# A change to a kernel

A Trainium2 kernel in raw Bass. Each change is traced through the code before it is run; then its result is given, and at the end why.

## The inputs

From the reference program:

~~~python
kernel_name = 'mk_seq_preln_d1_jaxref_r8_34a9e8'
~~~

The reference program's inputs, by name, type and shape:

~~~text
L0_attn_x: float32 [4, 1024, 128]
L0_attn_ln1_g: float32 [128]
L0_attn_ln1_b: float32 [128]
L0_attn_ln2_g: float32 [128]
L0_attn_ln2_b: float32 [128]
L0_attn_Wqkv: float32 [128, 384]
L0_attn_Wo: float32 [128, 128]
L0_attn_W1: float32 [128, 512]
L0_attn_b1: float32 [512]
L0_attn_W2: float32 [512, 128]
L0_attn_b2: float32 [128]
L0_ffn_Wq: float32 [128, 128]
L0_ffn_bq: float32 [128]
L0_ffn_Wk: float32 [128, 128]
L0_ffn_bk: float32 [128]
L0_ffn_Wv: float32 [128, 128]
L0_ffn_bv: float32 [128]
L0_ffn_Wo: float32 [128, 128]
L0_ffn_bo: float32 [128]
L0_ffn_Wg: float32 [128, 8]
L0_ffn_bg: float32 [8]
L0_ffn_W1: float32 [8, 128, 512]
L0_ffn_b1: float32 [8, 512]
L0_ffn_W2: float32 [8, 512, 128]
L0_ffn_b2: float32 [8, 128]
L0_ffn_g1: float32 [128]
L0_ffn_be1: float32 [128]
L0_ffn_g2: float32 [128]
L0_ffn_be2: float32 [128]
~~~

## The kernel

This version passes the check below. Parts that the changes do not touch are left out, as marked.

~~~python
from contextlib import ExitStack
import numpy as np
import concourse.bass as bass
from concourse import mybir
F32 = mybir.dt.float32
BF16 = mybir.dt.bfloat16
U32 = mybir.dt.uint32
ALU = mybir.AluOpType
ACT = mybir.ActivationFunctionType
AX = mybir.AxisListType
P = 128
B, S, D = 4, 1024, 128
H, DH = 16, 8
E, FF = 8, 512
FC = FF // P
HG = 4
NG = B * H // HG
NQT = S // P
G = 512
GT = G // P
HALVES = S // G
T = B * S
EPS = 1e-5
SCALE = float(DH) ** -0.5
LOW = -3.0e38
Q_SLOTS = (0, 0, 1, 1, 0, 2)
K_SLOTS = (0, 1, 0, 1, 2, 0)
NS = len(Q_SLOTS)
KS = NS * DH
M0 = 2 * KS
NRING = 8
QB = 3
def at_start(i):
    return isinstance(i, int) and i == 0
def attention_plan(causal):
    chunks = []
    for qt in range(NQT):
        for kh in range(HALVES):
            width = min(G, (qt + 1) * P - kh * G) if causal else G
            if width <= 0:
                continue
            masked = causal and kh == qt // GT
            for pair in range(2):
                for par in range(2):
                    chunks.append((qt, pair, par, kh, width, masked))
    steps = []
    for qh in range(HALVES):
        n = (qh + 1) * GT if causal else NQT
        for kt in range(n):
            diagonal = causal and kt >= qh * GT
            steps.append((qh, kt, (kt - qh * GT) * P if diagonal else 0, diagonal, kt == 0, kt == n - 1))
    order, c = [], 0
    lead = 8
    def some(upto):
        nonlocal c
        while c < min(upto, len(chunks)):
            order.append(("chunk", c))
            c += 1
    some(lead)
    for k, step in enumerate(steps):
        for pair in range(2):
            order.append(("unit", 2 * k + pair))
            some(lead + (2 * k + pair + 1) * (len(chunks) - lead) // (2 * len(steps)))
        if k:
            order.append(("values", k - 1))
    some(len(chunks))
    order.append(("values", len(steps) - 1))
    return chunks, steps, order
def build(nc, t, out):
    with ExitStack() as ctx:
        def sb(name, shape, dt=F32):
            return ctx.enter_context(nc.sbuf_tensor(name, shape, dt))
        def sem(name):
            return ctx.enter_context(nc.semaphore(name))
        dram = {}
        for n in (1, 2):
            for qk in "qk":
                dram[f"{qk}{n}"] = nc.dram_tensor(f"{qk}_slots{n}", [NG, 2, NS * DH, 2 * S], BF16, kind="Internal").ap()
            dram[f"o{n}"] = nc.dram_tensor(f"heads_out{n}", [NG, P, S], F32, kind="Internal").ap()
        x_ln_d = nc.dram_tensor("x_ln_d", [T, D], F32, kind="Internal").ap()
        x_mid_d = nc.dram_tensor("x_mid_d", [T, D], F32, kind="Internal").ap()
        z_d = nc.dram_tensor("z_d", [T, D], F32, kind="Internal").ap()
        x_in = t["x"].rearrange("b s d -> (b s) d")
        x_out = out.rearrange("b s d -> (b s) d")
        def tokens(dram_ap, b, half):
            return dram_ap[bass.ds(b * S + half * G, G), :].rearrange("(t p) d -> p t d", p=P)
        ident = sb("ident", [P, P])
        ident_b = sb("ident_b", [P, P], BF16)
        later_keys = sb("later_keys", [P, P], BF16)
# ... lines 90 to 135 left out
        q_rows = [[rows_work[:, QB + 2 * i + par, :].rearrange("p (l s) -> p l s", l=2) for par in range(2)]
                  for i in range(QB)]
# ... lines 138 to 147 left out
        max_T = sb("max_T", [HG * 3, S], BF16)
        o_sums = sb("o_sums", [P, HALVES, G])
        banks03 = ctx.enter_context(nc.psum_tensor("banks03", [P, 4, G], F32))
        bank = [banks03[:, i, :] for i in range(4)]
        bank += [ctx.enter_context(nc.psum_tensor(f"bank{i}", [P, G], F32))[:, :] for i in range(4, 8)]
# ... lines 153 to 155 left out
        def barrier(eng, n):
            eng.drain().then_inc(phase, 1)
            eng.wait_ge(phase, 5 * n)
        def carry_wait(dve):
            dve.memset(carrier[:, :], 0.0)
        class Norm:
            def __init__(self, name, slot):
                self.done = sem(name)
                self.slot = slot
            def statistics(self, dve, n, src):
                i = self.slot
                if n is not None:
# ... lines 168 to 176 left out
            def root(self, pool, n):
                i = self.slot
                pool.wait_ge(self.done, 5 * n + 2)
                pool.tensor_tensor(ve[:, i, :], mv[:, i, :, 1], eps_col[:, :], ALU.add).then_inc(self.done, 1)
                pool.wait_ge(self.done, 5 * n + 3)
                pool.tensor_tensor(rstd[:, i, :], ve[:, i, :], minus_half[:, :], ALU.pow).then_inc(self.done, 1)
            def apply(self, dve, n, dst, src):
                i = self.slot
                dve.wait_ge(self.done, 5 * n + 4)
                for g in range(GT):
                    last = dve.tensor_scalar(dst[:, g, :], src[:, g, :], mv[:, i, g, 0:1], rstd[:, i, g:g + 1],
                                             ALU.subtract, ALU.mult)
                last.then_inc(self.done, 1)
        class Project:
            def __init__(self, a):
                self.a = a
                names = ("zT", "hT", "qk", "v", "v_kept", "products", "rot", "high", "rest", "middle", "low", "stored")
                self.s = {x: sem(f"project{a}_{x}") for x in names}
            def pe(self, pe, n, z, z_sem, z_value):
                s, a = self.s, self.a
                pe.wait_ge(z_sem, z_value)
                pe.wait_ge(s["hT"], n)
                for g in range(GT):
                    last = pe.transpose(bank[5][:, g * P:(g + 1) * P], z[:, g, :], ident[:, :])
                last.then_inc(s["zT"], 1)
                pe.wait_ge(s["hT"], n + 1)
                pe.wait_ge(s["products"], n)
                for i in range(4):
                    last = pe.matmul(bank[i], w_qk[a][:, i, :], hT[:, :], start=True, stop=True)
                last.then_inc(s["qk"], 1)
                pe.wait_ge(s["v_kept"], n)
                for g in range(GT):
                    o = bank[4][:, g * P:(g + 1) * P]
                    last = pe.matmul(o, hT[:, g * P:(g + 1) * P], w_v[a][:, :], start=True, stop=(a == 1))
                    if a == 2:
                        last = pe.matmul(o, ones_row[:, :], rows[:, 0, :], start=False, stop=True)
                last.then_inc(s["v"], 1)
            def dve(self, dve, n, half):
                s, a = self.s, self.a
                dve.wait_ge(s["zT"], n + 1)
                dve.wait_ge(s["v"], n)
                if a == 1:
                    dve.tensor_scalar(hT[:, :], bank[5], cols1[:, 0:1], cols1[:, 1:2], ALU.mult, ALU.add).then_inc(s["hT"], 1)
                else:
                    dve.tensor_copy(hT[:, :], bank[5]).then_inc(s["hT"], 1)
                dve.wait_ge(s["qk"], n + 1)
                dve.wait_ge(s["rot"], n)
                for i in range(4):
                    to = (t_cos, t_sin)[i % 2][:, i // 2, :]
                    table = rope[a][:, i % 2, half * G:(half + 1) * G]
                    if a == 1:
                        last = dve.tensor_tensor(to, bank[i], table, ALU.mult)
                    else:
                        last = dve.scalar_tensor_tensor(to, bank[i], b_qk[:, i:i + 1], table, ALU.add, ALU.mult)
                last.then_inc(s["products"], 1)
                dve.wait_ge(s["products"], n + 1)
                dve.wait_ge(s["rest"], n)
                dve.tensor_tensor(rot[:, :, :], t_cos[:, :, :], t_sin[:, :, :], ALU.add).then_inc(s["rot"], 1)
                dve.wait_ge(s["high"], n + 1)
                dve.wait_ge(s["low"], n)
                dve.tensor_tensor(rest[:, :, :], rot[:, :, :], parts[:, 0, :, :], ALU.subtract).then_inc(s["rest"], 1)
                dve.wait_ge(s["middle"], n + 1)
                dve.tensor_tensor(parts[:, 2, :, :], rest[:, :, :], parts[:, 1, :, :], ALU.subtract).then_inc(s["low"], 1)
            def act(self, act, n, b, half):
                s = self.s
                act.wait_ge(s["rot"], n + 1)
                act.wait_ge(s["stored"], n * N_STORES)
                act.activation(parts[:, 0, :, :], rot[:, :, :], ACT.Copy).then_inc(s["high"], 1)
                act.wait_ge(s["v"], n + 1)
                to = v_all[:, bass.ts(b, S)].rearrange("p (h k c) -> p k h c", h=H // HG, k=NQT)
                act.activation(to[:, half * GT:(half + 1) * GT, :, :],
                               bank[4].rearrange("p (k h c) -> p k h c", k=GT, h=H // HG), ACT.Copy).then_inc(s["v_kept"], 1)
                act.wait_ge(s["rest"], n + 1)
                act.activation(parts[:, 1, :, :], rest[:, :, :], ACT.Copy).then_inc(s["middle"], 1)
            def sp(self, sp, n, b, half):
                s, a = self.s, self.a
                for part, ready in ((0, "high"), (1, "middle"), (2, "low")):
                    sp.wait_ge(s[ready], n + 1)
                    for qk, slots in enumerate((Q_SLOTS, K_SLOTS)):
                        for slot in range(NS):
                            if slots[slot] != part:
                                continue
                            d = dram["qk"[qk] + str(a)][bass.ts(b, H // HG), :, slot * DH:(slot + 1) * DH, :]
                            d = d.rearrange("g r d (l s) -> g r (d l) s", l=2)
                            for hg in range(H // HG):
                                sp.dma_start(d[hg, :, :, half * G:(half + 1) * G],
                                             parts[hg * 32:(hg + 1) * 32, part, qk, :]).then_inc(s["stored"], 16)
        N_STORES = 2 * NS * (H // HG) * 16
        proj = {a: Project(a) for a in (1, 2)}
        class Attention:
            def __init__(self, a):
                self.a = a
                self.causal = a == 1
                self.chunks, self.steps, self.order = attention_plan(self.causal)
                self.nc, self.ns, self.nu = len(self.chunks), len(self.steps), 2 * len(self.steps)
                names = ("v_in", "chunk", "chunk_max", "maxima", "max_T", "max_out", "max_in",
                         "scores", "exps", "values", "sums", "ready", "cleared")
                self.s = {x: sem(f"attend{a}_{x}") for x in names}
                self.rows_in = [sem(f"attend{a}_rows_in{i}") for i in range(QB)]
                self.out = [sem(f"attend{a}_out{i}") for i in range(HALVES)]
            def load(self, sp, i, buf):
                for tile, name in ((q_rows, "q"), (k_rows, "k")):
                    for par in range(2):
                        src = dram[f"{name}{self.a}"][bass.ds(i, 1), par, :, :].rearrange("o r s -> (o r) s")
                        to = tile[buf] if name == "k" else tile[buf][par]
                        sp.dma_start(to[par * KS:(par + 1) * KS, :, :].rearrange("p l s -> p (l s)"), src).then_inc(self.rows_in[buf], 16)
            def sp_maxima(self, sp, i, buf):
                sp.wait_ge(self.s["max_out"], i + 1)
                for j in range(HG):
                    pair, par = divmod(j, 2)
                    sp.dma_start(q_rows[buf][par][M0:M0 + 3, pair, :],
                                 max_T[3 * j:3 * j + 3, :]).then_inc(self.s["max_in"], 16)
            def sp(self, sp):
                sp.wait_ge(self.s["ready"], 1)
                for i in range(QB):
                    self.load(sp, i, i)
                self.sp_maxima(sp, 0, 0)
                def iteration(i, k, load):
                    self.sp_maxima(sp, i + 1, (k + 1) % QB)
                    if load:
                        sp.wait_ge(self.s["scores"], (i + 1) * self.nu)
                        self.load(sp, i + QB, k % QB)
                with sp.Fori(0, (NG - QB - 1) // QB) as r:
                    for k in range(QB):
                        iteration(QB * r + k, k, True)
                for i in range((NG - QB - 1) // QB * QB, NG - 1):
                    iteration(i, i, i + QB < NG)
            def pe(self, pe):
                s = self.s
                def chunk(g, c, buf, turn):
                    qt, pair, par, kh, width, masked = self.chunks[c]
                    if c == 0:
                        pe.wait_ge(self.rows_in[buf], 64 * (turn + 1))
                    if c >= 2 or not at_start(g):
                        pe.wait_ge(s["chunk_max"], g * self.nc + c - 1)
                    last = pe.matmul(bank[4 + c % 2][:, 0:width], q_rows[buf][par][0:M0, pair, qt * P:(qt + 1) * P],
                                     k_rows[buf][0:M0, pair, kh * G:kh * G + width], start=True, stop=not masked)
                    if masked:
                        last = pe.matmul(bank[4 + c % 2][:, width - P:width], ident_b[:, :], later_keys[:, :],
                                         start=False, stop=True)
                    last.then_inc(s["chunk"], 1)
                def maxima(g):
                    pe.wait_ge(s["maxima"], 5 * (g + 1))
                    if not at_start(g):
                        pe.wait_ge(s["max_out"], g)
                    view = bank[7].bitcast(BF16)
                    for qt in range(NQT):
                        last = pe.transpose(view[0:3 * HG, qt * P:(qt + 1) * P],
                                            max_parts[:, qt, :, :].rearrange("p j c -> p (j c)"), ident_b[:, :])
                    last.then_inc(s["max_T"], 1)
                def unit(i, u, buf):
                    qh, kt, c0, masked, *_ = self.steps[u // 2]
                    pair = u % 2
                    if u == 0:
                        pe.wait_ge(s["max_in"], 64 * (i + 1))
                    if u >= 2 or not at_start(i):
                        pe.wait_ge(s["exps"], i * self.nu + u - 1)
                    for par in range(2):
                        last = pe.matmul(bank[2 * (u % 2) + par][:, 0:G - c0], k_rows[buf][:, pair, kt * P:(kt + 1) * P],
                                         q_rows[buf][par][:, pair, qh * G + c0:(qh + 1) * G], start=True, stop=not masked)
                    if masked:
                        for par in range(2):
                            last = pe.matmul(bank[2 * (u % 2) + par][:, 0:P], ident_b[:, :], later_keys_T[:, :],
                                             start=False, stop=True)
                    last.then_inc(s["scores"], 1)
                def values(i, k, buf):
                    qh, kt, c0, _, first, last_kt = self.steps[k]
                    pe.wait_ge(s["exps"], i * self.nu + 2 * k + 2)
                    if k == 0:
                        pe.wait_ge(s["v_in"], i + 1)
                    if first and (qh or not at_start(i)):
                        pe.wait_ge(s["sums"], HALVES * i + qh)
                    for j in range(HG):
                        pair, par = divmod(j, 2)
                        last = pe.matmul(bank[6][32 * j:32 * j + 32, c0:G], v_ones[buf][:, kt, j, :],
                                         probs[:, (2 * k + pair) % NRING, par, 0:G - c0], start=first, stop=last_kt)
                    last.then_inc(s["values"], 1)
                def iteration(i, k, more, r=0):
                    for what, n in self.order:
                        if what == "chunk" and more:
                            chunk(i + 1, n, (k + 1) % QB, r + (k + 1) // QB)
                        if what == "unit":
                            unit(i, n, k % QB)
                        if what == "values":
                            values(i, n, k % QB)
                    if more:
                        maxima(i + 1)
                for c in range(self.nc):
                    chunk(0, c, 0, 0)
                maxima(0)
                iteration(0, 0, True)
                with pe.Fori(0, (NG - 2) // QB) as r:
                    for k in range(QB):
                        iteration(QB * r + (k + 1), k + 1, True, r)
                for i in range((NG - 2) // QB * QB + 1, NG):
                    iteration(i, i, i + 1 < NG)
            def dve(self, dve):
                s = self.s
                def chunk(g, c):
                    qt, pair, par, kh, width, _ = self.chunks[c]
                    n = g * self.nc + c
                    if c == 0 and not at_start(g):
                        dve.wait_ge(s["maxima"], 5 * g)
                    dve.wait_ge(s["chunk"], n + 1)
                    to = row_max[:, qt, 2 * pair + par, kh:kh + 1]
                    src = bank[4 + c % 2][:, 0:width]
                    dve.tensor_reduce(to, src, AX.X, ALU.max).then_inc(s["chunk_max"], 1)
                def maxima(g):
                    dve.wait_ge(s["chunk_max"], (g + 1) * self.nc)
                    dve.tensor_reduce(top_max[:, :], row_max[:, :, :, :].rearrange("p t j h -> p (t j) h"), AX.X,
                                      ALU.max).then_inc(s["maxima"], 1)
                    dve.wait_ge(s["maxima"], 5 * g + 1)
                    if not at_start(g):
                        dve.wait_ge(s["max_T"], g)
                    part = [max_parts[:, :, :, i] for i in range(3)]
                    tm = top_max[:, :].rearrange("p (t j) -> p t j", j=HG)
                    r0 = max_rest[:, 0, :].rearrange("p (t j) -> p t j", j=HG)
                    dve.tensor_scalar(part[0], tm, -1.0, None, ALU.mult).then_inc(s["maxima"], 1)
                    dve.wait_ge(s["maxima"], 5 * g + 2)
                    dve.scalar_tensor_tensor(r0, tm, -1.0, part[0], ALU.mult, ALU.subtract).then_inc(s["maxima"], 1)
                    dve.wait_ge(s["maxima"], 5 * g + 3)
                    dve.tensor_copy(part[1], r0).then_inc(s["maxima"], 1)
                    dve.wait_ge(s["maxima"], 5 * g + 4)
                    dve.tensor_tensor(part[2], r0, part[1], ALU.subtract).then_inc(s["maxima"], 1)
                def iteration(i):
                    for what, n in self.order:
                        if what == "chunk":
                            chunk(i + 1, n)
                    maxima(i + 1)
                dve.memset(row_max[:, :, :, :], LOW).then_inc(s["cleared"], 1)
                dve.wait_ge(s["cleared"], 1)
                for c in range(self.nc):
                    chunk(0, c)
                maxima(0)
                iteration(0)
                with dve.Fori(0, (NG - 2) // QB) as r:
                    for k in range(QB):
                        iteration(QB * r + (k + 1))
                for i in range((NG - 2) // QB * QB + 1, NG - 1):
                    iteration(i)
            def act(self, act):
                s = self.s
                def maxima(g):
                    act.wait_ge(s["max_T"], g + 1)
                    if not at_start(g):
                        act.wait_ge(s["max_in"], 64 * g)
                    act.activation(max_T[:, :], bank[7].bitcast(BF16)[0:3 * HG, :], ACT.Copy).then_inc(s["max_out"], 1)
                def unit(i, u):
                    _, _, c0, *_ = self.steps[u // 2]
                    act.wait_ge(s["scores"], i * self.nu + u + 1)
                    if u >= NRING or not at_start(i):
                        act.wait_ge(s["values"], i * self.ns + (u - NRING) // 2 + 1)
                    act.activation(probs[:, u % NRING, :, 0:G - c0], banks03[:, 2 * (u % 2):2 * (u % 2) + 2, 0:G - c0],
                                   ACT.Exp, scale=SCALE).then_inc(s["exps"], 1)
                def values(i, k):
                    qh, *_, last_kt = self.steps[k]
                    if not last_kt:
                        return
                    act.wait_ge(s["values"], i * self.ns + k + 1)
                    if not at_start(i):
                        act.wait_ge(self.out[qh], 16 * i)
                    act.activation(o_sums[:, qh, :], bank[6], ACT.Copy).then_inc(s["sums"], 1)
                def iteration(i, more):
                    for what, n in self.order:
                        if what == "unit":
                            unit(i, n)
                        if what == "values":
                            values(i, n)
                    if more:
                        maxima(i + 1)
                maxima(0)
                iteration(0, True)
                with act.Fori(0, (NG - 2) // QB) as r:
                    for k in range(QB):
                        iteration(QB * r + (k + 1), True)
                for i in range((NG - 2) // QB * QB + 1, NG):
                    iteration(i, i + 1 < NG)
            def pool(self, pool):
                s = self.s
                def v_in(g, buf):
                    if not at_start(g - 1) and not at_start(g):
                        pool.wait_ge(s["values"], (g - 1) * self.ns)
                    src = v_all[:, bass.ts(g, NQT * HG * DH)].rearrange("p (k j d) -> p k j d", k=NQT, j=HG)
                    pool.tensor_copy(v_ones[buf][:, :, :, 0:DH], src).then_inc(s["v_in"], 1)
                def store(i, qh):
                    pool.wait_ge(s["sums"], HALVES * i + qh + 1)
                    d = dram[f"o{self.a}"][bass.ds(i, 1), :, qh * G:(qh + 1) * G].rearrange("o p s -> (o p) s")
                    pool.dma_start(d, o_sums[:, qh, :]).then_inc(self.out[qh], 16)
                def iteration(i, k, more):
                    if more:
                        v_in(i + 1, (k + 1) % QB)
                    for qh in range(HALVES):
                        store(i, qh)
                for i in range(QB):
                    pool.memset(k_rows[i], 1.0)
                    for par in range(2):
                        pool.memset(q_rows[i][par], 0.0)
                    last = pool.memset(v_ones[i][:, :, :, :], 1.0)
                last.then_inc(s["ready"], 1)
                pool.wait_ge(s["ready"], 1)
                v_in(0, 0)
                iteration(0, 0, True)
                with pool.Fori(0, (NG - 2) // QB) as r:
                    for k in range(QB):
                        iteration(QB * r + (k + 1), k + 1, True)
                for i in range((NG - 2) // QB * QB + 1, NG):
                    iteration(i, i, i + 1 < NG)
                for qh in range(HALVES):
                    pool.wait_ge(self.out[qh], 16 * NG)
        at = {a: Attention(a) for a in (1, 2)}
        first = {x: sem(f"first_{x}") for x in ("x_in", "ln_out")}
        f_outer, f_inner = Norm("first_outer", 0), Norm("first_inner", 1)
        mid = {x: sem(f"mid_{x}") for x in ("in", "x2", "T", "yT", "up", "gelu", "down", "f", "x", "out")}
# ... lines 490 to 493 left out
        def groups(eng):
            for half in range(HALVES):
                yield 0, half, half
            with eng.Fori(1, B) as b:
                for half in range(HALVES):
                    yield b, half, b * HALVES + half
        def transposes(pe, to, src):
            for g in range(GT):
                last = pe.transpose(to[:, g * P:(g + 1) * P], src[:, g, :], ident[:, :])
            return last
        class Heads:
            def __init__(self, a, name):
                self.a = a
                self.s = {x: sem(f"{name}_{x}") for x in ("tokens", "rcp", "normal", "T", "kept", "product")}
            def pe(self, pe, n):
                s = self.s
                for g in range(GT):
                    for hg in range(HG):
                        last = pe.transpose(bank[g][:, hg * P:(hg + 1) * P], heads_in[:, hg, g * P:(g + 1) * P], ident[:, :])
                last.then_inc(s["tokens"], 1)
                pe.wait_ge(s["normal"], n + 1)
                pe.wait_ge(s["kept"], n)
                transposes(pe, bank[7], heads_tok).then_inc(s["T"], 1)
                pe.wait_ge(s["kept"], n + 1)
                for g in range(GT):
                    o = bank[6][:, g * P:(g + 1) * P]
                    last = pe.matmul(o, headsT[:, g * P:(g + 1) * P], w_o[self.a][:, :], start=True, stop=(self.a == 1))
                    if self.a == 2:
                        last = pe.matmul(o, ones_row[:, :], rows[:, 1, :], start=False, stop=True)
                last.then_inc(s["product"], 1)
            def dve(self, dve, n):
                s = self.s
                dve.wait_ge(s["tokens"], n + 1)
                view = banks03[:, :, :].rearrange("p t (h c) -> p t h c", h=H)
                dve.wait_ge(s["normal"], n)
                dve.reciprocal(sums_rcp[:, :, :], view[:, :, :, DH]).then_inc(s["rcp"], 1)
                dve.wait_ge(s["rcp"], n + 1)
                dve.wait_ge(s["T"], n)
                for g in range(GT):
                    last = dve.tensor_tensor(heads_tok[:, g, :].rearrange("p (h d) -> p h d", h=H), view[:, g, :, 0:DH],
                                             sums_rcp[:, g, :].rearrange("p (h o) -> p h o", o=1).broadcast_to([P, H, DH]),
                                             ALU.mult)
                last.then_inc(s["normal"], 1)
                dve.wait_ge(s["T"], n + 1)
                dve.wait_ge(s["product"], n)
                dve.tensor_copy(headsT[:, :], bank[7]).then_inc(s["kept"], 1)
        def down_product(pe, to, h, w, bias):
            for g in range(GT):
                for f in range(FC):
                    pe.matmul(to[:, g * P:(g + 1) * P], hidden[:, h, f, g * P:(g + 1) * P], w[:, f, :],
                              start=(f == 0), stop=False)
                last = pe.matmul(to[:, g * P:(g + 1) * P], ones_row[:, :], bias, start=False, stop=True)
            return last
        m_heads, e_heads = Heads(1, "mid_heads"), Heads(2, "end_heads")
        def flat(tile):
            return tile.rearrange("p t d -> p (t d)")
        block = ctx.enter_context(nc.Block())
        loads = []
        def constant(to, src):
            loads.append((to, src))
        constant(ident[:, :], t["ident"])
# ... lines 555 to 579 left out
        def ready(eng):
            eng.wait_ge(loaded, 16 * len(loads))
            eng.wait_ge(set_up, 1)
        @block.sync
        def _(sp):
            for to, src in loads:
                sp.dma_start(to, src).then_inc(loaded, 16)
            for b, half, n in groups(sp):
                sp.wait_ge(f_outer.done, 5 * n + 5)
                sp.dma_start(tokens(x_ln_d, b, half), xb).then_inc(first["ln_out"], 16)
                proj[1].sp(sp, n, b, half)
            sp.wait_ge(first["ln_out"], 16 * B * HALVES)
            sp.wait_ge(proj[1].s["stored"], N_STORES * B * HALVES)
            barrier(sp, 1)
            at[1].sp(sp)
            barrier(sp, 2)
            for b, half, n in groups(sp):
                sp.wait_ge(mid["x"], n + 1)
# ... lines 598 to 601 left out
            sp.wait_ge(mid["out"], 32 * B * HALVES)
            sp.wait_ge(proj[2].s["stored"], N_STORES * B * HALVES)
            barrier(sp, 3)
            at[2].sp(sp)
            barrier(sp, 4)
            for b, half, n in groups(sp):
                sp.wait_ge(end["y"], n + 1)
# ... lines 609 to 611 left out
        def _(pool):
# ... lines 613 to 617 left out
            for b, half, n in groups(pool):
                pool.wait_ge(f_outer.done, 5 * n)
                pool.dma_start(xt, tokens(x_in, b, half)).then_inc(first["x_in"], 16)
                f_outer.root(pool, n)
                f_inner.root(pool, n)
            barrier(pool, 1)
            at[1].pool(pool)
            barrier(pool, 2)
            for b, half, n in groups(pool):
                pool.wait_ge(mid["x"], n)
                pool.dma_start(heads_in[:, :, :], dram["o1"][bass.ds(b * HG, HG), :, half * G:(half + 1) * G]
                               .rearrange("g p s -> p g s")).then_inc(mid["in"], 16)
                pool.dma_start(xb, tokens(x_ln_d, b, half)).then_inc(mid["in"], 16)
                pool.dma_start(xt, tokens(x_in, b, half)).then_inc(mid["in"], 16)
                m_inner.root(pool, n)
                m_outer.root(pool, n)
            barrier(pool, 3)
            at[2].pool(pool)
            barrier(pool, 4)
            for b, half, n in groups(pool):
                pool.wait_ge(end["y"], n)
                pool.dma_start(heads_in[:, :, :], dram["o2"][bass.ds(b * HG, HG), :, half * G:(half + 1) * G]
                               .rearrange("g p s -> p g s")).then_inc(end["in"], 16)
                pool.dma_start(xb, tokens(z_d, b, half)).then_inc(end["in"], 16)
# ... lines 642 to 647 left out
        def _(pe):
            ready(pe)
            for b, half, n in groups(pe):
                proj[1].pe(pe, n, xz, f_inner.done, 5 * n + 5)
            barrier(pe, 1)
            at[1].pe(pe)
            barrier(pe, 2)
            for b, half, n in groups(pe):
                pe.wait_ge(mid["in"], 48 * (n + 1))
# ... lines 657 to 663 left out
                for f in range(FC):
                    pe.matmul(bank[f], w1[:, f * P:(f + 1) * P], yT[:, :], start=True, stop=True).then_inc(mid["up"], 1)
                pe.wait_ge(mid["gelu"], FC * (n + 1))
                down_product(pe, bank[6], 0, w2, rows[:, 2, :]).then_inc(mid["down"], 1)
                proj[2].pe(pe, n, xz, m_outer.done, 5 * n + 5)
            barrier(pe, 3)
            at[2].pe(pe)
            barrier(pe, 4)
            for b, half, n in groups(pe):
                pe.wait_ge(end["in"], 48 * (n + 1))
# ... lines 674 to 685 left out
                def up(e):
                    for f in range(FC):
                        if e:
                            pe.wait_ge(end["gelu"], FC * (E * n + e - 1) + f + 1)
                        pe.matmul(bank[f], ew1[:, e, f * P:(f + 1) * P], yT[:, :], start=True,
                                  stop=True).then_inc(end["up"], 1)
                up(0)
                for e in range(E):
# ... lines 694 to 701 left out
        def _(dve):
            ready(dve)
            for b, half, n in groups(dve):
                dve.wait_ge(first["x_in"], 16 * (n + 1))
                f_outer.statistics(dve, n, xt)
                dve.wait_ge(first["ln_out"], 16 * n)
                f_outer.apply(dve, n, xb, xt)
                dve.wait_ge(f_outer.done, 5 * n + 5)
                f_inner.statistics(dve, n, xb)
                dve.wait_ge(proj[1].s["zT"], n)
                f_inner.apply(dve, n, xz, xb)
                proj[1].dve(dve, n, half)
            barrier(dve, 1)
            at[1].dve(dve)
            barrier(dve, 2)
            for b, half, n in groups(dve):
                dve.wait_ge(mid["in"], 48 * (n + 1))
# ... lines 719 to 734 left out
                m_outer.apply(dve, n, xz, xf)
                proj[2].dve(dve, n, half)
            barrier(dve, 3)
            at[2].dve(dve)
            barrier(dve, 4)
            LINKS = 13
            for b, half, n in groups(dve):
                links = [0]
                def link(ins):
                    links[0] += 1
                    ins.then_inc(end["link"], 1)
                    dve.wait_ge(end["link"], LINKS * n + links[0])
                def rows_of(i):
                    return ln_rows[:, i:i + 1, :].broadcast_to([P, GT, D])
                dve.wait_ge(end["in"], 48 * (n + 1))
                e_heads.dve(dve, n)
# ... lines 751 to 801 left out
        def _(act):
            ready(act)
            for b, half, n in groups(act):
                proj[1].act(act, n, b, half)
            barrier(act, 1)
            at[1].act(act)
            barrier(act, 2)
            for b, half, n in groups(act):
                for f in range(FC):
                    act.wait_ge(mid["up"], FC * n + f + 1)
                    act.wait_ge(mid["down"], n)
                    act.activation(hidden[:, 0, f, :], bank[f], ACT.Gelu, bias=b1c[:, f:f + 1]).then_inc(mid["gelu"], 1)
                proj[2].act(act, n, b, half)
            barrier(act, 3)
            at[2].act(act)
            barrier(act, 4)
            for b, half, n in groups(act):
                for e in range(E):
                    for f in range(FC):
                        act.wait_ge(end["up"], FC * (E * n + e) + f + 1)
                        if e >= 2:
                            act.wait_ge(end["down"], E * n + e - 1)
                        else:
                            act.wait_ge(end["down"], E * n)
                        act.activation(hidden[:, e % 2, f, :], bank[f], ACT.Gelu,
# ... lines 827 to 837 left out
def _columns(half_split):
    own, partner = [], []
    for r in range(P):
        hg, par, d, pair = r // 32, r % 32 // 16, r % 16 // 2, r % 2
        head = hg * HG + pair * 2 + par
        own.append(head * DH + d)
        partner.append(head * DH + ((d + DH // 2) % DH if half_split else d ^ 1))
    return own, partner
def kernel(**inputs):
# ... lines 847 to 852 left out
    arrays = {
# ... lines 854 to 856 left out
        "iota_e": np.tile(np.arange(E, dtype=np.float32), (P, 1)),
# ... lines 858 to 880 left out
    t = {k[3:]: nc.dram_tensor(k, v.shape, mybir.dt.from_np(v.dtype), kind="ExternalInput").ap() for k, v in arrays.items()}
    out = nc.dram_tensor("out_x", (B, S, D), F32, kind="ExternalOutput").ap()
# ... lines 883 to 885 left out
~~~

## The check

Each version is built for the chip and then run in the instruction-level simulator with its race detector on. The run must end, and the outputs must be finite and agree with the reference within bounds. A version can fail by a data race, a semaphore race, a deadlock, NaN or inf, wrong values, a read of memory that it has not written, or a refusal by the build. The simulator fills memory that was never written with NaN and refuses most reads of bytes that still belong to an earlier tile. The race detector takes semaphore waits and drains, with what follows from them, as order. Queue order serves between TensorE's matmuls and transposes, except in the row-tile case below; on another engine it does not order a compute instruction's write after an earlier compute instruction's read, whatever the distance. It also counts as data races, when nothing orders them, two engines on one PSUM bank and 32-partition quadrant, reads included; two matmuls from different row tiles of one tiling mode into one bank and quadrant; and two Pool instructions in which different Q7 cores both read or both write the same 16 partitions, the cores being counted from each operand's start partition. A wait on an engine's compute instruction covers its earlier compute instructions. Most reads of SBUF or PSUM bytes last written under another tensor's name are refused, padding included.

## Change 1, to the kernel above

~~~diff
--- before.py
+++ after.py
@@ -30,8 +30,13 @@
 M0 = 2 * KS
 NRING = 8
 QB = 3
-def at_start(i):
-    return isinstance(i, int) and i == 0
+LEAD = 12
+COVER = 4
+CHUNK_BANKS = (4, 5, 7)
+def at(i, group):
+    return isinstance(i, int) and i == group
+def beyond(i):
+    return isinstance(i, int) and i >= NG
 def attention_plan(causal):
     chunks = []
     for qt in range(NQT):
@@ -49,22 +54,23 @@
         for kt in range(n):
             diagonal = causal and kt >= qh * GT
             steps.append((qh, kt, (kt - qh * GT) * P if diagonal else 0, diagonal, kt == 0, kt == n - 1))
+    n = len(chunks)
+    stream = [("chunk", 1, c) for c in range(LEAD, n)] + [("maxima", 1, 0)]
+    stream += [("chunk", 2, c) for c in range(LEAD)]
+    stream.insert(n - LEAD + 1 + COVER, ("transposes", 1, 0))
     order, c = [], 0
-    lead = 8
     def some(upto):
         nonlocal c
-        while c < min(upto, len(chunks)):
-            order.append(("chunk", c))
+        while c < upto:
+            order.append(stream[c])
             c += 1
-    some(lead)
     for k, step in enumerate(steps):
         for pair in range(2):
-            order.append(("unit", 2 * k + pair))
-            some(lead + (2 * k + pair + 1) * (len(chunks) - lead) // (2 * len(steps)))
+            order.append(("unit", 0, 2 * k + pair))
+            some((2 * k + pair + 1) * len(stream) // (2 * len(steps)))
         if k:
-            order.append(("values", k - 1))
-    some(len(chunks))
-    order.append(("values", len(steps) - 1))
+            order.append(("values", 0, k - 1))
+    order.append(("values", 0, len(steps) - 1))
     return chunks, steps, order
 def build(nc, t, out):
     with ExitStack() as ctx:
@@ -268,12 +274,16 @@
                 self.a = a
                 self.causal = a == 1
                 self.chunks, self.steps, self.order = attention_plan(self.causal)
+                self.slots = [event for event in self.order if event[0] in ("chunk", "transposes")]
+                assert QB * len(self.slots) % len(CHUNK_BANKS) == 0 and LEAD >= len(CHUNK_BANKS)
                 self.nc, self.ns, self.nu = len(self.chunks), len(self.steps), 2 * len(self.steps)
                 names = ("v_in", "chunk", "chunk_max", "maxima", "max_T", "max_out", "max_in",
                          "scores", "exps", "values", "sums", "ready", "cleared")
                 self.s = {x: sem(f"attend{a}_{x}") for x in names}
                 self.rows_in = [sem(f"attend{a}_rows_in{i}") for i in range(QB)]
                 self.out = [sem(f"attend{a}_out{i}") for i in range(HALVES)]
+            def chunk_bank(self, slot, k):
+                return bank[CHUNK_BANKS[(LEAD + (k + 1) * len(self.slots) + slot) % len(CHUNK_BANKS)]]
             def load(self, sp, i, buf):
                 for tile, name in ((q_rows, "q"), (k_rows, "k")):
                     for par in range(2):
@@ -303,23 +313,33 @@
                     iteration(i, i, i + QB < NG)
             def pe(self, pe):
                 s = self.s
-                def chunk(g, c, buf, turn):
+                def free(g, slot):
+                    before = slot - len(CHUNK_BANKS)
+                    if before >= 0:
+                        what, ahead, c = self.slots[before]
+                        g = g + ahead - self.slots[slot][1]
+                    else:
+                        what, ahead, c = self.slots[before + len(self.slots)]
+                        g = g + ahead - 1 - self.slots[slot][1]
+                    if beyond(g):
+                        return
+                    if what == "chunk":
+                        pe.wait_ge(s["chunk_max"], g * self.nc + c + 1)
+                    else:
+                        pe.wait_ge(s["max_out"], g + 1)
+                def chunk(g, c, buf, turn, to):
                     qt, pair, par, kh, width, masked = self.chunks[c]
                     if c == 0:
                         pe.wait_ge(self.rows_in[buf], 64 * (turn + 1))
-                    if c >= 2 or not at_start(g):
-                        pe.wait_ge(s["chunk_max"], g * self.nc + c - 1)
-                    last = pe.matmul(bank[4 + c % 2][:, 0:width], q_rows[buf][par][0:M0, pair, qt * P:(qt + 1) * P],
+                    last = pe.matmul(to[:, 0:width], q_rows[buf][par][0:M0, pair, qt * P:(qt + 1) * P],
                                      k_rows[buf][0:M0, pair, kh * G:kh * G + width], start=True, stop=not masked)
                     if masked:
-                        last = pe.matmul(bank[4 + c % 2][:, width - P:width], ident_b[:, :], later_keys[:, :],
+                        last = pe.matmul(to[:, width - P:width], ident_b[:, :], later_keys[:, :],
                                          start=False, stop=True)
                     last.then_inc(s["chunk"], 1)
-                def maxima(g):
+                def maxima(g, to):
                     pe.wait_ge(s["maxima"], 5 * (g + 1))
-                    if not at_start(g):
-                        pe.wait_ge(s["max_out"], g)
-                    view = bank[7].bitcast(BF16)
+                    view = to.bitcast(BF16)
                     for qt in range(NQT):
                         last = pe.transpose(view[0:3 * HG, qt * P:(qt + 1) * P],
                                             max_parts[:, qt, :, :].rearrange("p j c -> p (j c)"), ident_b[:, :])
@@ -329,7 +349,7 @@
                     pair = u % 2
                     if u == 0:
                         pe.wait_ge(s["max_in"], 64 * (i + 1))
-                    if u >= 2 or not at_start(i):
+                    if u >= 2 or not at(i, 0):
                         pe.wait_ge(s["exps"], i * self.nu + u - 1)
                     for par in range(2):
                         last = pe.matmul(bank[2 * (u % 2) + par][:, 0:G - c0], k_rows[buf][:, pair, kt * P:(kt + 1) * P],
@@ -344,49 +364,57 @@
                     pe.wait_ge(s["exps"], i * self.nu + 2 * k + 2)
                     if k == 0:
                         pe.wait_ge(s["v_in"], i + 1)
-                    if first and (qh or not at_start(i)):
+                    if first and (qh or not at(i, 0)):
                         pe.wait_ge(s["sums"], HALVES * i + qh)
                     for j in range(HG):
                         pair, par = divmod(j, 2)
                         last = pe.matmul(bank[6][32 * j:32 * j + 32, c0:G], v_ones[buf][:, kt, j, :],
                                          probs[:, (2 * k + pair) % NRING, par, 0:G - c0], start=first, stop=last_kt)
                     last.then_inc(s["values"], 1)
-                def iteration(i, k, more, r=0):
-                    for what, n in self.order:
-                        if what == "chunk" and more:
-                            chunk(i + 1, n, (k + 1) % QB, r + (k + 1) // QB)
-                        if what == "unit":
+                def iteration(i, k, r=0):
+                    slot = 0
+                    for what, ahead, n in self.order:
+                        if what == "unit" and not at(i, -1):
                             unit(i, n, k % QB)
-                        if what == "values":
+                        if what == "values" and not at(i, -1):
                             values(i, n, k % QB)
-                    if more:
-                        maxima(i + 1)
-                for c in range(self.nc):
-                    chunk(0, c, 0, 0)
-                maxima(0)
-                iteration(0, 0, True)
+                        if what not in ("chunk", "transposes"):
+                            continue
+                        if not beyond(i + ahead):
+                            free(i + ahead, slot)
+                            if what == "chunk":
+                                chunk(i + ahead, n, (k + ahead) % QB, r + (k + ahead) // QB, self.chunk_bank(slot, k))
+                            else:
+                                maxima(i + ahead, self.chunk_bank(slot, k))
+                        slot += 1
+                for c in range(LEAD):
+                    if c >= len(CHUNK_BANKS):
+                        pe.wait_ge(s["chunk_max"], c + 1 - len(CHUNK_BANKS))
+                    chunk(0, c, 0, 0, bank[CHUNK_BANKS[c % len(CHUNK_BANKS)]])
+                iteration(-1, -1)
+                iteration(0, 0)
                 with pe.Fori(0, (NG - 2) // QB) as r:
                     for k in range(QB):
-                        iteration(QB * r + (k + 1), k + 1, True, r)
+                        iteration(QB * r + (k + 1), k + 1, r)
                 for i in range((NG - 2) // QB * QB + 1, NG):
-                    iteration(i, i, i + 1 < NG)
+                    iteration(i, i)
             def dve(self, dve):
                 s = self.s
-                def chunk(g, c):
+                def chunk(g, c, to_bank):
                     qt, pair, par, kh, width, _ = self.chunks[c]
                     n = g * self.nc + c
-                    if c == 0 and not at_start(g):
+                    if c == 0 and not at(g, 0):
                         dve.wait_ge(s["maxima"], 5 * g)
                     dve.wait_ge(s["chunk"], n + 1)
                     to = row_max[:, qt, 2 * pair + par, kh:kh + 1]
-                    src = bank[4 + c % 2][:, 0:width]
+                    src = to_bank[:, 0:width]
                     dve.tensor_reduce(to, src, AX.X, ALU.max).then_inc(s["chunk_max"], 1)
                 def maxima(g):
                     dve.wait_ge(s["chunk_max"], (g + 1) * self.nc)
                     dve.tensor_reduce(top_max[:, :], row_max[:, :, :, :].rearrange("p t j h -> p (t j) h"), AX.X,
                                       ALU.max).then_inc(s["maxima"], 1)
                     dve.wait_ge(s["maxima"], 5 * g + 1)
-                    if not at_start(g):
+                    if not at(g, 0):
                         dve.wait_ge(s["max_T"], g)
                     part = [max_parts[:, :, :, i] for i in range(3)]
                     tm = top_max[:, :].rearrange("p (t j) -> p t j", j=HG)
@@ -398,33 +426,38 @@
                     dve.tensor_copy(part[1], r0).then_inc(s["maxima"], 1)
                     dve.wait_ge(s["maxima"], 5 * g + 4)
                     dve.tensor_tensor(part[2], r0, part[1], ALU.subtract).then_inc(s["maxima"], 1)
-                def iteration(i):
-                    for what, n in self.order:
-                        if what == "chunk":
-                            chunk(i + 1, n)
-                    maxima(i + 1)
+                def iteration(i, k):
+                    slot = 0
+                    for what, ahead, n in self.order:
+                        if what == "maxima" and not beyond(i + ahead):
+                            maxima(i + ahead)
+                        if what not in ("chunk", "transposes"):
+                            continue
+                        if what == "chunk" and not beyond(i + ahead):
+                            chunk(i + ahead, n, self.chunk_bank(slot, k))
+                        slot += 1
                 dve.memset(row_max[:, :, :, :], LOW).then_inc(s["cleared"], 1)
                 dve.wait_ge(s["cleared"], 1)
-                for c in range(self.nc):
-                    chunk(0, c)
-                maxima(0)
-                iteration(0)
+                for c in range(LEAD):
+                    chunk(0, c, bank[CHUNK_BANKS[c % len(CHUNK_BANKS)]])
+                iteration(-1, -1)
+                iteration(0, 0)
                 with dve.Fori(0, (NG - 2) // QB) as r:
                     for k in range(QB):
-                        iteration(QB * r + (k + 1))
+                        iteration(QB * r + (k + 1), k + 1)
                 for i in range((NG - 2) // QB * QB + 1, NG - 1):
-                    iteration(i)
+                    iteration(i, i)
             def act(self, act):
                 s = self.s
-                def maxima(g):
+                def maxima(g, src):
                     act.wait_ge(s["max_T"], g + 1)
-                    if not at_start(g):
+                    if not at(g, 0):
                         act.wait_ge(s["max_in"], 64 * g)
-                    act.activation(max_T[:, :], bank[7].bitcast(BF16)[0:3 * HG, :], ACT.Copy).then_inc(s["max_out"], 1)
+                    act.activation(max_T[:, :], src.bitcast(BF16)[0:3 * HG, :], ACT.Copy).then_inc(s["max_out"], 1)
                 def unit(i, u):
                     _, _, c0, *_ = self.steps[u // 2]
                     act.wait_ge(s["scores"], i * self.nu + u + 1)
-                    if u >= NRING or not at_start(i):
+                    if u >= NRING or not at(i, 0):
                         act.wait_ge(s["values"], i * self.ns + (u - NRING) // 2 + 1)
                     act.activation(probs[:, u % NRING, :, 0:G - c0], banks03[:, 2 * (u % 2):2 * (u % 2) + 2, 0:G - c0],
                                    ACT.Exp, scale=SCALE).then_inc(s["exps"], 1)
@@ -433,28 +466,29 @@
                     if not last_kt:
                         return
                     act.wait_ge(s["values"], i * self.ns + k + 1)
-                    if not at_start(i):
+                    if not at(i, 0):
                         act.wait_ge(self.out[qh], 16 * i)
                     act.activation(o_sums[:, qh, :], bank[6], ACT.Copy).then_inc(s["sums"], 1)
-                def iteration(i, more):
-                    for what, n in self.order:
-                        if what == "unit":
+                turned = self.slots.index(("transposes", 1, 0))
+                def iteration(i, k):
+                    for what, ahead, n in self.order:
+                        if what == "unit" and not at(i, -1):
                             unit(i, n)
-                        if what == "values":
+                        if what == "values" and not at(i, -1):
                             values(i, n)
-                    if more:
-                        maxima(i + 1)
-                maxima(0)
-                iteration(0, True)
+                        if what == "transposes" and not beyond(i + ahead):
+                            maxima(i + ahead, self.chunk_bank(turned, k))
+                iteration(-1, -1)
+                iteration(0, 0)
                 with act.Fori(0, (NG - 2) // QB) as r:
                     for k in range(QB):
-                        iteration(QB * r + (k + 1), True)
+                        iteration(QB * r + (k + 1), k + 1)
                 for i in range((NG - 2) // QB * QB + 1, NG):
-                    iteration(i, i + 1 < NG)
+                    iteration(i, i)
             def pool(self, pool):
                 s = self.s
                 def v_in(g, buf):
-                    if not at_start(g - 1) and not at_start(g):
+                    if not at(g - 1, 0) and not at(g, 0):
                         pool.wait_ge(s["values"], (g - 1) * self.ns)
                     src = v_all[:, bass.ts(g, NQT * HG * DH)].rearrange("p (k j d) -> p k j d", k=NQT, j=HG)
                     pool.tensor_copy(v_ones[buf][:, :, :, 0:DH], src).then_inc(s["v_in"], 1)
@@ -483,7 +517,7 @@
                     iteration(i, i, i + 1 < NG)
                 for qh in range(HALVES):
                     pool.wait_ge(self.out[qh], 16 * NG)
-        at = {a: Attention(a) for a in (1, 2)}
+        attend = {a: Attention(a) for a in (1, 2)}
         first = {x: sem(f"first_{x}") for x in ("x_in", "ln_out")}
         f_outer, f_inner = Norm("first_outer", 0), Norm("first_inner", 1)
         mid = {x: sem(f"mid_{x}") for x in ("in", "x2", "T", "yT", "up", "gelu", "down", "f", "x", "out")}
@@ -591,7 +625,7 @@
             sp.wait_ge(first["ln_out"], 16 * B * HALVES)
             sp.wait_ge(proj[1].s["stored"], N_STORES * B * HALVES)
             barrier(sp, 1)
-            at[1].sp(sp)
+            attend[1].sp(sp)
             barrier(sp, 2)
             for b, half, n in groups(sp):
                 sp.wait_ge(mid["x"], n + 1)
@@ -602,7 +636,7 @@
             sp.wait_ge(mid["out"], 32 * B * HALVES)
             sp.wait_ge(proj[2].s["stored"], N_STORES * B * HALVES)
             barrier(sp, 3)
-            at[2].sp(sp)
+            attend[2].sp(sp)
             barrier(sp, 4)
             for b, half, n in groups(sp):
                 sp.wait_ge(end["y"], n + 1)
@@ -621,7 +655,7 @@
                 f_outer.root(pool, n)
                 f_inner.root(pool, n)
             barrier(pool, 1)
-            at[1].pool(pool)
+            attend[1].pool(pool)
             barrier(pool, 2)
             for b, half, n in groups(pool):
                 pool.wait_ge(mid["x"], n)
@@ -632,7 +666,7 @@
                 m_inner.root(pool, n)
                 m_outer.root(pool, n)
             barrier(pool, 3)
-            at[2].pool(pool)
+            attend[2].pool(pool)
             barrier(pool, 4)
             for b, half, n in groups(pool):
                 pool.wait_ge(end["y"], n)
@@ -650,7 +684,7 @@
             for b, half, n in groups(pe):
                 proj[1].pe(pe, n, xz, f_inner.done, 5 * n + 5)
             barrier(pe, 1)
-            at[1].pe(pe)
+            attend[1].pe(pe)
             barrier(pe, 2)
             for b, half, n in groups(pe):
                 pe.wait_ge(mid["in"], 48 * (n + 1))
@@ -667,7 +701,7 @@
                 down_product(pe, bank[6], 0, w2, rows[:, 2, :]).then_inc(mid["down"], 1)
                 proj[2].pe(pe, n, xz, m_outer.done, 5 * n + 5)
             barrier(pe, 3)
-            at[2].pe(pe)
+            attend[2].pe(pe)
             barrier(pe, 4)
             for b, half, n in groups(pe):
                 pe.wait_ge(end["in"], 48 * (n + 1))
@@ -712,7 +746,7 @@
                 f_inner.apply(dve, n, xz, xb)
                 proj[1].dve(dve, n, half)
             barrier(dve, 1)
-            at[1].dve(dve)
+            attend[1].dve(dve)
             barrier(dve, 2)
             for b, half, n in groups(dve):
                 dve.wait_ge(mid["in"], 48 * (n + 1))
@@ -735,7 +769,7 @@
                 m_outer.apply(dve, n, xz, xf)
                 proj[2].dve(dve, n, half)
             barrier(dve, 3)
-            at[2].dve(dve)
+            attend[2].dve(dve)
             barrier(dve, 4)
             LINKS = 13
             for b, half, n in groups(dve):
@@ -804,7 +838,7 @@
             for b, half, n in groups(act):
                 proj[1].act(act, n, b, half)
             barrier(act, 1)
-            at[1].act(act)
+            attend[1].act(act)
             barrier(act, 2)
             for b, half, n in groups(act):
                 for f in range(FC):
@@ -813,7 +847,7 @@
                     act.activation(hidden[:, 0, f, :], bank[f], ACT.Gelu, bias=b1c[:, f:f + 1]).then_inc(mid["gelu"], 1)
                 proj[2].act(act, n, b, half)
             barrier(act, 3)
-            at[2].act(act)
+            attend[2].act(act)
             barrier(act, 4)
             for b, half, n in groups(act):
                 for e in range(E):
~~~

### Trace

1. Hunks in diff order.
- `at_start` becomes `at(i, group)` and `beyond(i)`. New constants are `LEAD = 12`, `COVER = 4`, `CHUNK_BANKS = (4, 5, 7)`.
- `attention_plan`: one stream of `("chunk", 1, c)`, `("maxima", 1, 0)`, `("chunk", 2, c)` and `("transposes", 1, 0)`, spread over the units.
- `Attention.__init__`: `self.slots`, an assert, and `chunk_bank`.
- `pe`: `free`, `chunk`, `maxima` and `iteration` now use banks 4, 5, 7, with `chunk_max`, `max_out`, `rows_in` and `maxima` waits.
- `dve`, `act`: the same stream, with banks chosen by slot. `act` reads the transposes from a rotating bank instead of bank 7.
- `pool`: only the helper name changes. The dict `at` becomes `attend`.

2. Names. `at = {...}` inside `build` would have shadowed the new module function, but it is now `attend`, and all ten uses (`sp`, `pool`, `pe`, `dve`, `act`, two each) are renamed. Every printed `at_start` is replaced. `at(i, 0)` is false for a loop register, so the waits are emitted inside `Fori`.

3. Plan numbers. Causal: qt 0..3 give 4 chunks each and qt 4..7 give 8 each, so 48 chunks; 12 steps, 24 units. Non-causal: 64 chunks, 16 steps, 32 units. The stream holds n-12 chunks, the maxima, 12 chunks and the transposes, so n+2 entries. `insert(n - LEAD + 1 + COVER, ...)` puts the transposes after chunk 3 of the next-but-one group. The last `some` call reaches `len(stream)`, so nothing is lost. Slots number n+1: 49 and 65. The assert sees 147 or 195, both multiples of 3, and 12 >= 3.

4. Do all three engines agree on the bank? The prefix uses c % 3 for c = 0..11. Iteration -1 gives (12 + slot) % 3, which continues it. Iteration 0 adds 49 or 65, also continuous. In `Fori`, i = 3r + k + 1 and the k argument differs from i by 3r; 3r times any slot count is 0 mod 3. The tail (13, 14, 15) passes i itself. `pe` and `dve` both do `slot += 1` for a transposes slot and for skipped events. `act` uses `turned`, 40 or 56, the slot `pe` reaches. They agree.

5. Does `free` wait on the right occupant? For `before >= 0`, g becomes i + ahead of the event three slots back. Otherwise it becomes i - 1 + that ahead.
- Iteration -1, slot 0: `slots[46]` is `("chunk", 2, 9)`, g = 0 + 2 - 1 - 1 = 0, so the wait is `chunk_max` >= 10. Prefix chunk 9 was in bank index 0, and slot 0 is index 0. Correct.
- Causal slot 43 follows the transposes at 40: wait `max_out` >= i + 2, exactly `act`'s copy of group i + 1.
- Prefix c = 3 waits for `chunk_max` >= 1.

6. Does skipping a `beyond` predecessor expose an older reader? At i = 14, group 16 is absent. Causal transposes of group 15 at slot 40 have predecessor slot 37, which is skipped, so no bank wait is emitted. The real older occupant is slot 34, chunk 46 of group 15. But `maxima` on `pe` waits `s["maxima"]` >= 80, and `dve` reaches that only after `chunk_max` >= 16*48. The reader is finished. Non-causal is alike: slot 56, then 53 skipped, 50 being chunk 62. At i = 15 all stream events are beyond. In `Fori` i + 2 is at most 14, so no register group needs the test.

7. Counters. Chunks go group 0: 0..11, 12..n-1, then group 1: 0..11, and so on, monotone in g*nc + c on both `pe` and `dve`. Thus `chunk` and `chunk_max` thresholds still name one event. `dve` runs 13 and 14 in its tail; iteration 14 completes group 15 and its maxima. Final maxima count is 80.

8. Row buffers two groups ahead. Chunk 0 of group i + 2 waits `rows_in[buf]` >= 64*(turn + 1). Group 15 at i = 13: buf 15 % 3 = 0, turn 5, wait 384 = 64*6; loads of groups 0, 3, 6, 9, 12, 15 give that. In `Fori`, (3r + kp + ahead)//3 = r + (kp + ahead)//3. At i = -1, buf 0 and 1 with turn 0.
Could a load overwrite rows still wanted? `load(sp, i + QB, ...)` waits `scores` >= (i+1)*nu; group i's chunks precede those units on `pe`, and its buffer is i % 3, while the chunks running ahead use (i+1) % 3 and (i+2) % 3. No overlap. The maxima rows M0..M0+2 (96..98) are outside the chunks' 0:M0.

9. Is there a cycle through SP? Group i + 2's load is in SP iteration i - 1, after `max_out` >= i + 1 (transposes of i, in `pe` iteration i - 1) and `scores` >= i*nu. Both precede the chunk's wait in `pe` iteration i. The first three loads come before any `max_out` wait, so iteration -1 has its rows.

10. Is there a cycle among PE, DVE and ACT? `pe` issues four cover chunks before the transposes. Cover chunk 3 waits for chunk 0 of that group being reduced, which `dve` does after `maxima(g)`. `dve.maxima(g)` waits `max_T` >= g, the transposes of g - 1, one iteration earlier on `pe`. So it finishes without the new transposes. `act.maxima(i+1)` waits `max_in` >= 64*(i+1), which `pe` unit 0 of i already required. Units before it in `act`'s list are before it in `pe`'s list; their `values` waits look at least four steps back. For group 0 the `max_in` wait is omitted. Every wait points backwards.

11. SBUF hazards. `row_max` is rewritten by chunk 0 of g only after `maxima` >= 5*g. `max_parts` is rewritten after `max_T` >= g. `max_T` is rewritten after `max_in` >= 64*g, full DMA counts; SP issues the next group's DMAs only after the following `max_out`, so increments of two groups do not mix.

12. PSUM legality. The transposes fill 12 partitions by 1024 bf16, one 2 KiB bank, in any of banks 4, 5, 7, all the same shape and each its own tensor. The Trainium skill's PSUM page says a 2-byte transpose writes in pairs and never accumulates; unit step, even length and a start on a 4-byte boundary put each element at its own address. The next chunk uses `start=True`, clearing the bank's bits, and the masked second product adds only over `width - P:width`, written just before. K is 96 or 128, both starting at row 0, so no different row tiles arise. `dve` reads only 0:width, bytes of the latest chunk. ACT's read and a later PE write are separated by the `max_out` wait, as that page's bank rule needs. Bank 6 and banks 0..3 keep their old waits.

13. Phase edges. Banks 4, 5, 7 are used by projections, but `barrier` drains all five engines before and after attention. Unprinted lines include no stream code.

14. Weighing. No fault was reached. The riskiest new access is the transposes and chunks sharing a rotating bank with two readers; `pe.wait_ge(s["max_out"], g + 1)` and `pe.wait_ge(s["chunk_max"], g * self.nc + c + 1)` close it, and the skipped wait at i = 14 is closed by `pe.wait_ge(s["maxima"], 5 * (g + 1))`. The forecast is a pass.

Verdict before the run: it passes the check (chance of passing: 90 in 100).

### Result

The version passed the check.

## Why change 1 passed

A near version deadlocked:

~~~text
DeadlockException: Deadlock detected!
simulate(): machine quiescent with 5 timeline(s) still parked — deadlock:
  The program has branches, so an instruction said to be still to come may never run.
  Core 0: PE is stuck at I-4339 (EventSemaphore, just before kernel.py:344): attend1_chunk_max (Sem129) is 768 and must be >= 770. Everything found on this core that adds to it has run; DVE I-10450 (TensorReduce, kernel.py:411) is the last in program order.
[cut]
~~~

From that version to this one:

~~~diff
--- before.py
+++ after.py
@@ -322,6 +322,6 @@
                         what, ahead, c = self.slots[before + len(self.slots)]
                         g = g + ahead - 1 - self.slots[slot][1]
-                        if isinstance(g, int) and g < 0:
-                            return
+                    if beyond(g):
+                        return
                     if what == "chunk":
                         pe.wait_ge(s["chunk_max"], g * self.nc + c + 1)
~~~

The easiest place to break was the end of the group sequence, where the three-bank rotation has holes. At i = 14 the stream still owes the transposes of group 15, causal slot 40. Three slots back, `self.slots[37]` is `("chunk", 2, 1)`, so `free` computes g = 15 + 2 - 1 = 16, a group that does not exist. `if beyond(g): return` drops that wait.

The near version's return stood only in the other branch and tested `g < 0`; slot 40 takes the `before >= 0` branch. It therefore asked for `chunk_max` >= 16 * 48 + 1 + 1 = 770. Sixteen groups of 48 chunks give 768, exactly the message's two values, on `attend1_chunk_max`.

Dropping the wait does not expose the bank. Its older occupant is slot 34, chunk 46 of group 15, and `pe.wait_ge(s["maxima"], 5 * (g + 1))` follows; DVE reaches that count only after `chunk_max` >= 768. The rule comes from code and message: a wait must have increments that can meet it, and a skipped wait needs another order to the last reader. The near version was stopped in attention 1; the same arithmetic for attention 2 is not run. A simulator pass settles nothing about the chip.

The trace in hindsight. Step 6 decided it: it found the missing group 16 at i = 14, slots 40, 37 and 34, and named the `maxima` wait that covers the older reader. It weighed the skipped wait as a bank hazard and did not spell out that keeping the wait would hang; the near run shows that side.

No step that bears on the verdict is false. Step 13 is loose on one bank: the printed `Project` uses banks 0 to 5, and bank 7 is written in `Heads.pe`; its argument from the barriers is unchanged. Recounted: 49 and 65 slots, 384 for group 15's rows, 80 for the last maxima, `max_out` >= i + 2 at slot 43. Step 13's "Unprinted lines include no stream code" rested on left-out lines. The pass settles, for the simulator, the cycle questions of steps 9 and 10 and the bank agreement of step 4.

To carry over. When a software-pipelined stream reuses banks by slot, work out at the last groups which occupant each slot's wait names: drop the wait if that group never runs, then find the wait that still orders the older reader before the write.
